# A change to a kernel

A Trainium2 kernel in Tile for eight cores. Each change is traced through the code before it is run; then its result is given, and at the end why.

## The inputs

From the reference program:

~~~python
kernel_name = 'mk_vit_tower_d1_tok_img2048_r4_05d85d'
~~~

The reference program's inputs, by name, type and shape, before any split over the cores:

~~~text
x: bfloat16 [32, 64, 64, 2]
L0_tok_A: bfloat16 [64, 64, 64, 2]
L0_tok_B: bfloat16 [64, 64, 2]
L0_tok_log_dt: bfloat16 [64, 1]
L0_attn_wq: bfloat16 [512, 512]
L0_attn_wk: bfloat16 [512, 512]
L0_attn_wv: bfloat16 [512, 512]
L0_attn_wo: bfloat16 [512, 512]
L0_attn_fq1_w: bfloat16 [32, 32]
L0_attn_fq1_b: bfloat16 [32]
L0_attn_fq2_w: bfloat16 [32, 32]
L0_attn_fq2_b: bfloat16 [32]
L0_attn_fk1_w: bfloat16 [32, 32]
L0_attn_fk1_b: bfloat16 [32]
L0_attn_fk2_w: bfloat16 [32, 32]
L0_attn_fk2_b: bfloat16 [32]
L0_attn_norm_w: bfloat16 [32]
L0_ffn_gate_w: bfloat16 [512, 32]
L0_ffn_w_gate: bfloat16 [32, 512, 192]
L0_ffn_w_up: bfloat16 [32, 512, 192]
L0_ffn_w_down: bfloat16 [32, 192, 512]
~~~

## The kernel

This version passes the check below. Parts that the changes do not touch are left out, as marked.

~~~python
from contextlib import ExitStack
from concourse import bass, mybir
from concourse.masks import make_identity
from concourse.kernels.custom_comms.mesh import tile_mesh_alltoall_device, tile_mesh_allgather_device
F32 = mybir.dt.float32
F32R = mybir.dt.float32r
F16 = mybir.dt.float16
BF = mybir.dt.bfloat16
I32 = mybir.dt.int32
ALU = mybir.AluOpType
AF = mybir.ActivationFunctionType
AX = mybir.AxisListType
PSUM = bass.MemoryType.PSUM
DRAM = bass.MemoryType.DRAM
RG = [list(range(8))]
ALL8 = ("core_a", "core_b", "hbm")
NH = 8
EPS = 1e-5
def input_shard_spec():
    return {
        "x": (None, ALL8, None, None),
        "L0_tok_A": (ALL8, None, None, None),
        "L0_tok_B": (ALL8, None, None),
        "L0_tok_log_dt": (ALL8, None),
    }
def _exp_fp32(nc, pool, out, x, n):
    V = nc.vector
    ki = pool.tile([128, n], I32, name="exp_ki")
    kf = pool.tile([128, n], F32, name="exp_kf")
    r = pool.tile([128, n], F32, name="exp_r")
    q = pool.tile([128, n], F32, name="exp_q")
# ... lines 32 to 39 left out
    r2 = pool.tile([128, n], F32, name="exp_r2")
    q2 = pool.tile([128, n], F32, name="exp_q2")
# ... lines 42 to 51 left out
def kernel(tc, ins, outs):
    nc = tc.nc
    V, S, G, PE = nc.vector, nc.scalar, nc.gpsimd, nc.tensor
    out = outs[0]
    pid = nc.vector.partition_id()
    with (
        tc.tile_pool(name="const", bufs=1) as cp,
        tc.tile_pool(name="attw", bufs=1) as awp,
        tc.tile_pool(name="dram", bufs=1, space=DRAM) as dp,
        tc.tile_pool(name="wts", bufs=7) as wp,
        tc.tile_pool(name="mid", bufs=1) as mp,
    ):
        dt = cp.tile([128, NH], F32, name="dt")
        send = mp.tile([128, 8, 8, 4, 4], F32, name="send")
        recv = mp.tile([128, 8, 8, 4, 4], F32, name="recv")
        wqT = awp.tile([128, 4, 512], BF, name="wqT")
        wkT = awp.tile([128, 4, 512], BF, name="wkT")
        wvT = awp.tile([128, 4, 512], BF, name="wvT")
        woT = awp.tile([128, 4, 4, 128], BF, name="woT")
        fT = awp.tile([128, 4, 128], BF, name="fT")
        fb = awp.tile([128, 4], F32, name="fb")
        fbq = awp.tile([128, 1], F32, name="fbq")
        nw = awp.tile([128, 1], F32, name="nw")
        gw = awp.tile([128, 4, 32], F32, name="gw")
        epst = cp.tile([128, 1], F32, name="epst")
        V.memset(epst[:], EPS)
        warm = cp.tile([128, 1], F32, name="warm")
        S.activation(warm[:], epst[:], AF.Abs_reciprocal_sqrt)
        wz = cp.tile([128, 512], BF, name="wz")
        V.memset(wz[:], 0.0)
        idf = cp.tile([128, 128], F32, name="idf")
        idb = cp.tile([128, 128], BF, name="idb")
        make_identity(nc, idb[:])
        make_identity(nc, idf[:])
        id16 = cp.tile([128, 128], F16, name="id16")
        G.tensor_copy(id16[:], idf[:])
        id2 = cp.tile([128, 128], F16, name="id2")
        G.tensor_scalar(id2[:], idf[:], 2.0, None, ALU.mult)
        idn = cp.tile([128, 128], F16, name="idn")
        G.tensor_scalar(idn[:], idf[:], -1.0, None, ALU.mult)
        with tc.tile_pool(name="ssm", bufs=1) as sp:
            ldt = sp.tile([128, NH], BF, name="ldt")
            nc.sync.dma_start(out=ldt[:], in_=ins["L0_tok_log_dt"].rearrange("h o -> o h").to_broadcast([128, NH]))
            a_raw = sp.tile([128, NH, 64, 2], BF, name="a_raw")
# ... lines 96 to 98 left out
            b_raw = sp.tile([8, 64, 2], BF, name="b_raw")
            nc.scalar.dma_start(out=b_raw[:], in_=ins["L0_tok_B"][:, :, :])
            c_raw = sp.tile([128, 2, 64, 2], BF, name="c_raw")
# ... lines 102 to 105 left out
            wo_nat = sp.tile([128, 4, 512], BF, name="wo_nat")
            for nm in ("wq", "wk", "wv"):
                wnat[nm] = sp.tile([128, 4, 512], BF, name=nm + "_nat")
                nc.sync.dma_start(out=wnat[nm][:], in_=ins["L0_attn_" + nm].rearrange("(c p) d -> p c d", p=128))
            nc.sync.dma_start(out=wo_nat[:], in_=ins["L0_attn_wo"].rearrange("(p b) d -> p b d", b=4))
            f_nat = sp.tile([32, 4, 32], BF, name="f_nat")
            fb_raw = sp.tile([32, 4], BF, name="fb_raw")
            nw_raw = sp.tile([32, 1], BF, name="nw_raw")
# ... lines 114 to 117 left out
            gw_raw = sp.tile([128, 4, 32], BF, name="gw_raw")
            nc.sync.dma_start(out=gw_raw[:], in_=ins["L0_ffn_gate_w"].rearrange("(p b) e -> p b e", b=4))
            GR = range(2)
            def t16(nm, g, bufs=1):
                return sp.tile([128, 4, 128], F16, name=f"{nm}{g}", bufs=bufs)
            Bm = [sp.tile([128, 4, 128], BF, name=f"Bm{g}") for g in GR]
            BT = [sp.tile([128, 4, 128], BF, name=f"BT{g}") for g in GR]
# ... lines 125 to 130 left out
            ldf = sp.tile([128, NH], F32, name="ldf")
            V.tensor_copy(ldf[:], ldt[:])
            _exp_fp32(nc, sp, dt[:], ldf[:], NH)
            hf = sp.tile([128, NH], F32, name="hf")
            V.tensor_scalar(hf[:], dt[:], 0.5, None, ALU.mult)
            h2f = sp.tile([128, NH], F32, name="h2f")
            V.tensor_tensor(h2f[:], hf[:], hf[:], ALU.mult)
            h3f = sp.tile([128, NH], F32, name="h3f")
            V.tensor_tensor(h3f[:], h2f[:], hf[:], ALU.mult)
            h4f = sp.tile([128, NH], F32, name="h4f")
            V.tensor_tensor(h4f[:], h2f[:], h2f[:], ALU.mult)
            with tc.tile_pool(name="ps_s", bufs=1, space=PSUM) as pp:
                pa = [pp.tile([128, 4, 128], F32, name=f"pa{g}") for g in GR]
                pb = [pp.tile([128, 4, 128], F32, name=f"pb{g}") for g in GR]
                pc = [pp.tile([128, 4, 128], F32, name=f"pc{g}") for g in GR]
                trp = pp.tile([128, 8, 128], BF, name="trp")
                smp = pp.tile([128, 2, 256], F32, name="smp")
                def half(t):
                    return t[:].rearrange("p a b -> p (a b)")[:, 0:256].rearrange("p (h m) -> p h m", m=64)
                def bch(t, g):
                    return t[:, 4 * g:4 * g + 4].unsqueeze(2).to_broadcast([128, 4, 128])
                def keep_warm(ps, n):
                    for _ in range(n):
                        PE.matmul(ps, wz[:, 0:128], wz[:])
# ... lines 155 to 161 left out
                for g in GR:
# ... lines 163 to 168 left out
                    S.copy(b2t[:], pb[g][:])
                    B2.append(b2)
                    B2T.append(b2t)
                    hi_, p0, p1t = t16("HI", g), t16("P0", g), t16("P1T", g)
                    h2i = t16("H2I", g)
# ... lines 174 to 178 left out
                    V.tensor_tensor(p1t[:], p0[:], h2i[:], ALU.add)
                    HI.append(hi_)
                    P1T.append(p1t)
                R2, Q, QT = [], [], []
                for g in GR:
                    for j in range(4):
                        PE.matmul(pa[g][:, j, :], B2T[g][:, j, :], B2[g][:, j, :])
                    for j in range(4):
                        PE.matmul(pb[g][:, j, :], id16[:], id16[:], start=True, stop=False)
                        PE.matmul(pb[g][:, j, :], HI[g][:, j, :], BT[g][:, j, :], start=False, stop=False)
                        PE.matmul(pb[g][:, j, :], B2[g][:, j, :], P1T[g][:, j, :], start=False, stop=True)
                    for j in range(4):
                        PE.matmul(pc[g][:, j, :], id16[:], id16[:], start=True, stop=False)
                        PE.matmul(pc[g][:, j, :], HI[g][:, j, :], Bm[g][:, j, :], start=False, stop=False)
                        PE.matmul(pc[g][:, j, :], P1T[g][:, j, :], B2[g][:, j, :], start=False, stop=True)
                    r2, q, qt = t16("R2", g), t16("Q", g), t16("QT", g)
                    V.tensor_tensor(r2[:], pa[g][:], bch(h4f, g), ALU.mult)
                    S.copy(qt[:], pb[g][:])
                    S.copy(q[:], pc[g][:])
                    R2.append(r2)
                    Q.append(q)
                    QT.append(qt)
                for g in GR:
                    nth, ntl = t16("NTh", g), t16("NTl", g)
                    ntf = sp.tile([128, 4, 128], F32, name=f"NTf{g}")
# ... lines 204 to 207 left out
                    G.tensor_tensor(ntl[:], ntf[:], nth[:], ALU.subtract)
                    NTh.append(nth)
                    NTl.append(ntl)
                X, XT = [], []
                for g in GR:
                    for j in range(4):
                        PE.matmul(pa[g][:, j, :], id16[:], Q[g][:, j, :], start=True, stop=False)
                        PE.matmul(pa[g][:, j, :], QT[g][:, j, :], R2[g][:, j, :], start=False, stop=True)
                    for j in range(4):
                        PE.matmul(pb[g][:, j, :], id16[:], QT[g][:, j, :], start=True, stop=False)
                        PE.matmul(pb[g][:, j, :], R2[g][:, j, :], QT[g][:, j, :], start=False, stop=True)
                    x_, xt_ = t16("X", g), t16("XT", g)
                    S.copy(x_[:], pa[g][:])
                    V.tensor_copy(xt_[:], pb[g][:])
                    X.append(x_)
                    XT.append(xt_)
                Res = []
                for g in GR:
                    for j in range(4):
                        o = pc[g][:, j, :]
                        PE.matmul(o, id16[:], id16[:], start=True, stop=False)
                        PE.matmul(o, idn[:], X[g][:, j, :], start=False, stop=False)
                        PE.matmul(o, NTh[g][:, j, :], X[g][:, j, :], start=False, stop=False)
                        PE.matmul(o, NTl[g][:, j, :], X[g][:, j, :], start=False, stop=True)
                    r_ = t16("Res", g)
                    S.activation(r_[:], pc[g][:], AF.Copy, scale=2.0)
                    Res.append(r_)
                D1T = []
                for g in GR:
# ... lines 237 to 239 left out
                    S.activation(d_[:], pa[g][:], AF.Copy, scale=0.5)
                    D1T.append(d_)
                def evac_embed(ps, nm, g):
                    hi, lo = t16(nm + "h", g, 2), t16(nm + "l", g, 2)
                    L, R = slice(0, 64), slice(64, 128)
                    S.copy(hi[:, :, L], ps)
                    V.tensor_tensor(lo[:, :, L], ps, hi[:, :, L], ALU.subtract)
                    V.tensor_scalar(hi[L, :, R], hi[R, :, L], -1.0, None, ALU.mult)
                    G.tensor_copy(hi[R, :, R], hi[L, :, L])
                    S.activation(lo[L, :, R], lo[R, :, L], AF.Copy, scale=-1.0)
                    G.tensor_copy(lo[R, :, R], lo[L, :, L])
                    return hi, lo
                Ah, Al, Th, Tl = [None] * 2, [None] * 2, [None] * 2, [None] * 2
                L = slice(0, 64)
                for g in GR:
                    psA, psT = half(pc[g]), half(pb[g])
                    for j in range(4):
                        PE.matmul(psT[:, j, :], X[g][:, j, :], id2[:, L], start=True, stop=False)
                        PE.matmul(psT[:, j, :], idn[:], id16[:, L], start=False, stop=False)
                        PE.matmul(psT[:, j, :], Res[g][:, j, :], XT[g][:, j, L], start=False, stop=False)
                        PE.matmul(psT[:, j, :], Res[g][:, j, :], D1T[g][:, j, L], start=False, stop=True)
                    for j in range(4):
                        PE.matmul(psA[:, j, :], id2[:], X[g][:, j, L], start=True, stop=False)
                        PE.matmul(psA[:, j, :], idn[:], id16[:, L], start=False, stop=False)
                        PE.matmul(psA[:, j, :], XT[g][:, j, :], Res[g][:, j, L], start=False, stop=False)
                        PE.matmul(psA[:, j, :], D1T[g][:, j, :], Res[g][:, j, L], start=False, stop=True)
                    Th[g], Tl[g] = evac_embed(psT, "T", g)
                    Ah[g], Al[g] = evac_embed(psA, "A", g)
                bde = sp.tile([8, 2, 64], BF, name="bde")
                cde = sp.tile([128, 2, 2, 64], BF, name="cde")
                bv = sp.tile([128, NH], F16, name="bv")
                Yh = [sp.tile([128, 4, 8, 4, 4], F16, name=f"Yh{g}") for g in GR]
                Yl = [sp.tile([128, 4, 8, 4, 4], F16, name=f"Yl{g}") for g in GR]
# ... lines 273 to 287 left out
                def x_init(g, t_h, t_l):
                    xp = pc[g][:].rearrange("p a b -> p (a b)")[:, 0:4]
                    for j in range(4):
                        b_ = bv[:, 4 * g + j:4 * g + j + 1]
                        PE.matmul(xp[:, j:j + 1], t_h[:, j, :], b_, start=True, stop=False)
                        PE.matmul(xp[:, j:j + 1], t_l[:, j, :], b_, start=False, stop=False)
                        PE.matmul(xp[:, j:j + 1], id16[:], b_, start=False, stop=True)
                    x0 = sp.tile([128, 4], F32, name=f"x0{g}")
                    V.tensor_tensor(x0[:], xp, hf[:, 4 * g:4 * g + 4], ALU.mult)
                    V.tensor_copy(Xch[g][:, :, 0], x0[:])
                    V.tensor_tensor(Xcl[g][:, :, 0], x0[:], Xch[g][:, :, 0], ALU.subtract)
                def y_step(src, dst, A_h, A_l, g):
                    yp = smp[:, g, :].rearrange("p (b h m) -> p b h m", b=2, h=4)
                    for k, b in enumerate(src):
                        for j in range(4):
                            o = yp[:, k, j, :].rearrange("p (r c) -> p r c", r=8)
                            PE.matmul(o, A_h[:, j, :], Yh[g][:, j, :, b, :], start=True, stop=False)
                            PE.matmul(o, A_l[:, j, :], Yh[g][:, j, :, b, :], start=False, stop=False)
                            PE.matmul(o, A_h[:, j, :], Yl[g][:, j, :, b, :], start=False, stop=True)
                    for k, b in enumerate(dst):
                        o = yp[:, k].rearrange("p h (r c) -> p h r c", r=8)
                        S.copy(Yh[g][:, :, :, b, :], o)
                        V.tensor_tensor(Yl[g][:, :, :, b, :], o, Yh[g][:, :, :, b, :], ALU.subtract)
                def x_step(s0, n, d0, T_h, T_l, g):
                    xp = pc[g][:].rearrange("p a b -> p (a b)")[:, 0:128].rearrange("p (h m) -> p h m", h=4)
                    for j in range(4):
                        o = xp[:, j, 0:n]
                        PE.matmul(o, T_h[:, j, :], Xch[g][:, j, s0:s0 + n], start=True, stop=False)
                        PE.matmul(o, T_h[:, j, :], Xcl[g][:, j, s0:s0 + n], start=False, stop=False)
                        PE.matmul(o, T_l[:, j, :], Xch[g][:, j, s0:s0 + n], start=False, stop=True)
                    S.copy(Xch[g][:, :, d0:d0 + n], xp[:, :, 0:n])
                    V.tensor_tensor(Xcl[g][:, :, d0:d0 + n], xp[:, :, 0:n], Xch[g][:, :, d0:d0 + n], ALU.subtract)
                def square(g, want_a=True):
                    psA, psT = half(pa[g]), half(pb[g])
                    ah, al, th, tl = Ah[g], Al[g], Th[g], Tl[g]
# ... lines 323 to 335 left out
                    if want_a:
                        Ah[g], Al[g] = evac_embed(psA, "A", g)
                    return ah, al, th, tl
                def transpose_w(nm, b2):
                    dst = {"wq": wqT, "wk": wkT, "wv": wvT}[nm]
                    src = wnat[nm]
                    for b in (2 * b2, 2 * b2 + 1):
                        for dc in range(4):
                            PE.transpose(trp[:, (b % 2) * 4 + dc, :], src[:, dc, b::4], idb[:])
                    S.copy(dst[:, 2 * b2, :], trp[:, 0:4, :].rearrange("p a d -> p (a d)"))
                    V.tensor_copy(dst[:, 2 * b2 + 1, :], trp[:, 4:8, :].rearrange("p a d -> p (a d)"))
                def prep_f():
                    G.memset(fT[:], 0.0)
                    fps = trp[:].rearrange("p a d -> p (a d)")
                    for i in range(4):
                        PE.transpose(fps[0:32, i * 32:i * 32 + 32], f_nat[:, i, :], idb[0:32, 0:32])
                    for g in range(4):
                        P = slice(32 * g, 32 * g + 32)
                        V.tensor_copy(fT[P, :, P], fps[0:32, 0:128].rearrange("p (i d) -> p i d", i=4))
                        G.tensor_copy(fb[P, :], fb_raw[:])
                        G.tensor_copy(nw[P, :], nw_raw[:])
                    G.tensor_copy(gw[:], gw_raw[:])
                    G.tensor_scalar(fbq[:], fb[:, 0:1], 32 ** -0.5, None, ALU.mult)
                prep_bc()
                for s in range(7):
                    for g in GR:
# ... lines 362 to 365 left out
                        elif s == 1:
                            y_step((0, 1), (2, 3), ah, al, g)
                        else:
                            n = 1 << (s - 2)
                            x_step(0, n, n, th, tl, g)
# ... lines 371 to 377 left out
                for g in GR:
                    for j in range(4):
                        ps = pa[g][:, j, :]
                        yh = Yh[g][:, j].rearrange("p r b c -> p (r b c)")
                        yl = Yl[g][:, j].rearrange("p r b c -> p (r b c)")
                        PE.matmul(ps, Xch[g][:, j, :], yh, start=True, stop=False)
                        PE.matmul(ps, Xch[g][:, j, :], yl, start=False, stop=False)
                        last_k = PE.matmul(ps, Xcl[g][:, j, :], yh, start=False, stop=True)
                    for q in range(2):
                        h = 4 * g + 2 * q
                        src = pa[g][:, 2 * q:2 * q + 2, :].rearrange("p h (r x) -> p h r x", r=8)
                        dst = send[:, :, h:h + 2].rearrange("p r h b c -> p h r (b c)")
                        if q:
                            last_v = V.tensor_copy(dst, src)
                        else:
                            last_s = S.copy(dst, src)
                tile_mesh_alltoall_device(
                    tc, recv[:].rearrange("p s h b c -> p s (h b c)"), send[:].rearrange("p r h b c -> p r (h b c)"),
                    replica_groups=RG)
                with tc.issue_after(last_k.ins), tc.issue_after(last_s.ins), tc.issue_after(last_v.ins):
                    flat = "p a d -> p (a d)"
                    tr = [trp[:].rearrange(flat)] + [x[:].rearrange(flat).bitcast(BF) for x in (pc[0], pb[0], pb[1])]
                    for b2 in range(2):
                        for b in range(2):
                            for dc in range(4):
                                o = (4 * b + dc) * 128
                                PE.transpose(tr[b2][:, o:o + 128], wnat["wv"][:, dc, 2 * b2 + b::4], idb[:])
                        (V.tensor_copy if b2 else S.copy)(wvT[:, 2 * b2:2 * b2 + 2, :].rearrange("p b d -> p (b d)"), tr[b2])
                    for b2 in range(2):
                        for b in range(2):
                            for g in range(4):
                                o = (4 * b + g) * 128
                                PE.transpose(tr[2 + b2][:, o:o + 128], wo_nat[:, 2 * b2 + b, g * 128:g * 128 + 128], idb[:])
                        (V.tensor_copy if b2 else S.copy)(
                            woT[:, 2 * b2:2 * b2 + 2].rearrange("p b g d -> p (b g d)"), tr[2 + b2])
                    keep_warm(smp[:].rearrange("p a b -> p (a b)"), 4)
        onef = cp.tile([128, 128], F32, name="onef")
        G.memset(onef[:], 1.0)
        onem = cp.tile([128, 128], F32, name="onem")
        G.memset(onem[:], 1.0 / 512.0)
        oner = cp.tile([128, 128], F32R, name="oner")
        G.tensor_copy(oner[:], onem[:])
        oneh = cp.tile([128, 2], F32, name="oneh")
        G.memset(oneh[:], 0.5 / 128.0)
        oneb = cp.tile([128, 128], BF, name="oneb")
        G.tensor_copy(oneb[:], onef[:])
        trif = cp.tile([128, 128], F32, name="trif")
        G.affine_select(out=trif[:], in_=onef[:], compare_op=ALU.is_gt, fill=0.0, base=0,
                        pattern=[[1, 128]], channel_multiplier=-1)
        trib = cp.tile([128, 128], BF, name="trib")
        G.tensor_copy(trib[:], trif[:])
        mask = cp.tile([128, 64], F32, name="mask")
        for hb in range(2):
            G.affine_select(out=mask[hb * 64:hb * 64 + 64, :], in_=onef[hb * 64:hb * 64 + 64, 0:64],
                            compare_op=ALU.is_ge, fill=0.0, base=0, pattern=[[1, 64]], channel_multiplier=-1)
        blkf = cp.tile([128, 128], F32, name="blkf")
        G.memset(blkf[:], 0.0)
        for g in range(4):
            G.memset(blkf[32 * g:32 * g + 32, 32 * g:32 * g + 32], 1.0 / 32.0)
        blkr = cp.tile([128, 128], F32R, name="blkr")
        G.tensor_copy(blkr[:], blkf[:])
        ltt = cp.tile([128, 8, 8], F32, name="ltt")
        G.memset(ltt[:], 0.0)
        for r in range(1, 8):
            G.memset(ltt[:, r, 0:r], 1.0)
        ltm = cp.tile([128, 8], F32, name="ltm")
        V.tensor_copy(ltm[:], ltt[:].rearrange("p r s -> p (r s)")[:, bass.ds(pid * 8, 8)])
        def load_pair(j):
            g_ = wp.tile([128, 2, 4, 192], BF, name="wg")
            u_ = wp.tile([128, 2, 4, 192], BF, name="wu")
            d_ = wp.tile([128, 3, 512], BF, name="wd")
            e2 = slice(2 * j, 2 * j + 2)
            nc.sync.dma_start(out=g_[:], in_=ins["L0_ffn_w_gate"][e2].rearrange("e (p k) i -> p e k i", k=4))
            nc.sync.dma_start(out=u_[:], in_=ins["L0_ffn_w_up"][e2].rearrange("e (p k) i -> p e k i", k=4))
            wd = ins["L0_ffn_w_down"]
            nc.sync.dma_start(out=d_[:, 0:2, :], in_=wd[e2, 0:128, :].rearrange("e p d -> p e d"))
            for e in range(2):
                nc.sync.dma_start(out=d_[64 * e:64 * e + 64, 2, :], in_=wd[2 * j + e, 128:192, :])
            w3 = wp.tile([128, 2, 4, 128], BF, name="w3")
            for i, w_ in enumerate((g_, u_)):
                G.tensor_copy(w3[:, i].rearrange("p k (e c) -> p k e c", e=2), w_[:, :, :, 128:192].rearrange("p e k c -> p k e c"))
            return g_, u_, d_, w3
        def rv(t, b0, b1):
            return recv[:].rearrange("p s h b c -> p b c (s h)")[:, b0:b1, 2 * t:2 * t + 2, :]
        h2 = [mp.tile([128, 4, 128], F32, name=f"h2_{t}") for t in range(2)]
        h2b = [mp.tile([128, 4, 128], F16, name=f"h2b_{t}") for t in range(2)]
        xb = mp.tile([128, 4, 256], BF, name="xb")
        lg = mp.tile([128, 2, 32], F32, name="lg")
        rsh = mp.tile([128, 2], F32, name="rsh")
        top = mp.tile([128, 2, 8], F32, name="top")
        rep = mp.tile([128, 2, 32], F32, name="rep")
        nmax = mp.tile([128, 2], F32, name="nmax")
        wt = mp.tile([128, 2, 32], F32, name="wt")
        inn = mp.tile([128, 2, 32], F32, name="inn")
        mb = mp.tile([128, 2, 32], BF, name="mb")
        wsum = mp.tile([128, 2], F32, name="wsum")
        cnt = mp.tile([128, 32], F32, name="cnt")
        call = mp.tile([128, 8, 32], F32, name="call")
        base = mp.tile([128, 32], F32, name="base")
        cl = mp.tile([128, 32, 8], F32, name="cl")
        pos = mp.tile([128, 2, 32], F32, name="pos")
        wtb = mp.tile([128, 2, 32], BF, name="wtb")
        wT = mp.tile([32, 256], BF, name="wT")
        ex = mp.tile([128, 2, 32], F32, name="ex")
        EARLY = 5
        SPLIT = 5
        HOLD = 7
        TT = (slice(0, 128), slice(128, 256))
        ALLT = slice(0, 256)
        with (
            tc.tile_pool(name="moe0", bufs=1) as ep0,
            tc.tile_pool(name="ps_f", bufs=2, space=PSUM) as pf,
            ExitStack() as stack,
        ):
# ... lines 492 to 494 left out
            def gate_up_mm(j, T):
                if j not in weights:
                    weights[j] = load_pair(j)
                wg_, wu_, _, w3_ = weights[j]
                n = T.stop - T.start
                for ch in range(3):
                    gu = cur_pf[turn[0] % len(cur_pf)].tile([128, 2, 256], F32, name="gu")
                    turn[0] += 1
                    for i, ww in enumerate((wg_, wu_)):
                        for b in range(4):
                            st = dict(start=b == 0, stop=b == 3)
                            w_ = ww[:, ch, b, 0:128] if ch < 2 else w3_[:, i, b, :]
                            PE.matmul(gu[:, i, 0:n], w_, xb[:, b, T], **st)
                    yield ch, gu[:, :, 0:n]
            early = {}
            with tc.tile_pool(name="att", bufs=1) as ap, tc.tile_pool(name="ps_w", bufs=6, space=PSUM) as pw:
                def ln1_mean(t):
                    lnp = pw.tile([128, 512], F32, name="w")
                    mean = lnp[:, 0:128].rearrange("p (c i) -> p c i", c=2)
                    for b in range(4):
                        PE.matmul(mean, onem[:], rv(t, b, b + 1)[:, 0], start=b == 0, stop=b == 3)
                    xc = ap.tile([128, 4, 128], F32, name="xc", bufs=2)
                    x2 = ap.tile([128, 4, 128], F32R, name="x2", bufs=2)
                    for q in range(2):
                        B = slice(2 * q, 2 * q + 2)
                        V.tensor_tensor(xc[:, B].rearrange("p b (c i) -> p b c i", c=2), rv(t, 2 * q, 2 * q + 2),
                                        mean.unsqueeze(1).to_broadcast([128, 2, 2, 64]), ALU.subtract)
                        S.activation(x2[:, B], xc[:, B], AF.Square)
                    return xc, x2
                def ln1_norm(xc, x2):
                    lnp = pw.tile([128, 512], F32, name="w")
                    for b in range(4):
                        PE.matmul(lnp[:, 0:128], oner[:], x2[:, b], start=b == 0, stop=b == 3)
                    rs = ap.tile([128, 128], F32, name="rs", bufs=2)
                    S.activation(rs[:], lnp[:, 0:128], AF.Abs_reciprocal_sqrt, bias=epst[:])
                    xn = ap.tile([128, 4, 128], F32, name="xn", bufs=2)
                    xh = ap.tile([128, 4, 128], BF, name="xh", bufs=2)
                    xl = ap.tile([128, 4, 128], BF, name="xl", bufs=2)
                    for q in range(2):
                        B = slice(2 * q, 2 * q + 2)
                        V.tensor_tensor(xn[:, B], xc[:, B], rs[:].unsqueeze(1).to_broadcast([128, 2, 128]), ALU.mult)
                        S.copy(xh[:, B], xn[:, B])
                    for q in range(2):
                        B = slice(2 * q, 2 * q + 2)
                        V.tensor_tensor(xl[:, B], xn[:, B], xh[:, B], ALU.subtract)
                    return xh, xl
                def proj(wT, xh, xl):
                    ps = pw.tile([128, 512], F32, name="w")
                    for i, x_ in enumerate((xh, xl)):
                        for b in range(4):
                            for g in range(4):
                                PE.matmul(ps[:, g * 128:g * 128 + 128], wT[:, b, g * 128:g * 128 + 128], x_[:, b],
                                          start=i + b + g == 0, stop=i + b + g == 7)
                    qh = ap.tile([128, 512], BF, name="qh", bufs=2)
                    ql = ap.tile([128, 512], BF, name="ql", bufs=2)
                    S.copy(qh[:], ps[:])
                    V.tensor_tensor(ql[:], ps[:], qh[:], ALU.subtract)
                    return qh, ql
                def fmap(i0, qh, ql):
                    p1 = pw.tile([128, 512], F32, name="w")
                    p2 = pw.tile([128, 512], F32, name="w")
                    for i, pt in ((i0, p1), (i0 + 1, p2)):
                        PE.matmul(pt[:], fT[:, i, :], qh[:], start=True, stop=False)
                        PE.matmul(pt[:], fT[:, i, :], ql[:], start=False, stop=True)
                    q1 = ap.tile([128, 512], F32, name="q1", bufs=2)
                    if i0 == 0:
                        S.activation(q1[:], p1[:], AF.Identity, bias=fbq[:], scale=32 ** -0.5)
                    else:
                        S.activation(q1[:], p1[:], AF.Identity, bias=fb[:, i0:i0 + 1])
                    fin = ap.tile([128, 4, 128], F32, name=f"fin{i0}", bufs=2)
                    V.scalar_tensor_tensor(fin[:].rearrange("p a b -> p (a b)"), p2[:],
                                           fb[:, i0 + 1:i0 + 2], q1[:], ALU.add, ALU.mult)
                    return fin
                def vproj(xh, xl):
                    ps = pw.tile([128, 512], F32, name="w")
                    for b in range(4):
                        PE.matmul(ps[:], xh[:, b], wvT[:, b, :], start=b == 0, stop=False)
                    for b in range(4):
                        PE.matmul(ps[:], xl[:, b], wvT[:, b, :], start=False, stop=b == 3)
                    v = ap.tile([128, 512], F32, name="v", bufs=2)
                    S.copy(v[:], ps[:])
                    return v
                def warm_up(n):
                    wps = pw.tile([128, 512], F32, name="w")
                    for _ in range(n):
                        PE.matmul(wps[:], wz[:, 0:128], wz[:])
                def scores(qf, kf):
                    sm = ap.tile([128, 4, 4, 64], F32, name="sm", bufs=2)
                    sps = [pw.tile([128, 512], F32, name="w") for i in range(4)]
# ... lines 584 to 590 left out
                    for r in range(4):
                        V.tensor_tensor(sm[:, r], sps[r], mask[:].unsqueeze(1).to_broadcast([128, 4, 64]), ALU.mult)
                    return sm
                def attend(sm, v, pool_, tag):
                    ops = [pool_.tile([128, 512], F32, name=tag) for i in range(2)]
                    ops = [x[:, 0:256].rearrange("p (g i) -> p g i", g=4) for x in ops]
                    for g in range(4):
                        for r in range(4):
                            hd = (g * 4 + r) * 32
                            for bb in range(2):
                                P = slice(64 * bb, 64 * bb + 64)
                                PE.matmul(ops[bb][32 * r:32 * r + 32, g, :], v[P, hd:hd + 32], sm[P, r, g, :])
                    o2s = []
                    for bb in range(2):
                        o2 = ap.tile([128, 256], F32R, name="o2", bufs=4)
                        S.activation(o2[:], ops[bb].rearrange("p g i -> p (g i)"), AF.Square)
                        o2s.append(o2)
                    return ops, o2s
                def rms(ops, o2s):
                    msp = pw.tile([128, 512], F32, name="w")
                    for bb in range(2):
                        PE.matmul(msp[:, 256 * bb:256 * bb + 256], blkr[:], o2s[bb][:])
                    rr = ap.tile([128, 2, 4, 64], F32, name="rr", bufs=2)
                    S.activation(rr[:].rearrange("p b g i -> p (b g i)"), msp[:], AF.Abs_reciprocal_sqrt, bias=epst[:])
                    onh = ap.tile([128, 4, 2, 64], F16, name="onh", bufs=2)
                    onl = ap.tile([128, 4, 2, 64], F16, name="onl", bufs=2)
                    on = ap.tile([128, 4, 2, 64], F32, name="on", bufs=2)
# ... lines 618 to 620 left out
                    for bb in range(2):
                        V.tensor_tensor(onl[:, :, bb, :], on[:, :, bb, :], onh[:, :, bb, :], ALU.subtract)
                    return onh, onl
                def wo_res(t, onh, onl):
                    wps = pw.tile([128, 512], F32, name="w")
                    for i, o_ in enumerate((onh, onl)):
                        for b in range(4):
                            for g in range(4):
# ... lines 629 to 636 left out
                def ln2_mean(t):
                    stp = pw.tile([128, 512], F32, name="w")
                    mean = stp[:, 0:128]
                    for b in range(4):
                        PE.matmul(mean, onem[:], h2[t][:, b], start=b == 0, stop=b == 3)
                    xf = ap.tile([128, 4, 128], F32, name="xf", bufs=2)
                    y2 = ap.tile([128, 4, 128], F32R, name="y2", bufs=2)
                    for q in range(2):
                        B = slice(2 * q, 2 * q + 2)
                        V.tensor_tensor(xf[:, B], h2[t][:, B], mean.unsqueeze(1).to_broadcast([128, 2, 128]), ALU.subtract)
                        S.activation(y2[:, B], xf[:, B], AF.Square)
                    return xf, y2
                def ln2_norm(t, xf, y2, busy=lambda n: None):
                    stp = pw.tile([128, 512], F32, name="w")
# ... lines 651 to 655 left out
                    rs2 = ap.tile([128, 128], F32, name="rs2", bufs=2)
                    S.activation(rs2[:], var, AF.Abs_reciprocal_sqrt, bias=epst[:])
                    busy(3)
                    V.tensor_copy(lg[:, t, :], lgp)
                    V.max(top[:, t, :], lg[:, t, :])
                    V.match_replace(rep[:, t, :], top[:, t, :], lg[:, t, :], -3.0e38)
                    V.tensor_tensor(mb[:, t, :], rep[:, t, :], lg[:, t, :], ALU.not_equal)
                    V.tensor_tensor(xb[:, :, TT[t]], xf[:], rs2[:].unsqueeze(1).to_broadcast([128, 4, 128]), ALU.mult)
                    PE.matmul(vT, rs2[:], oneh[:])
                    V.tensor_copy(rsh[:, t:t + 1], vT[:, 0:1])
                    V.tensor_scalar(nmax[:, t:t + 1], top[:, t, 0:1], rsh[:, t:t + 1], -1.0, ALU.mult, ALU.mult)
                def gate_a():
                    gpt = pw.tile([128, 512], F32, name="w")
                    gps = gpt[:, 0:128].rearrange("p (a e) -> p a e", a=4)
                    PE.matmul(gps[:, 2, :], oneb[:], mb[:, 0, :], start=True, stop=False)
                    PE.matmul(gps[:, 2, :], oneb[:], mb[:, 1, :], start=False, stop=True)
                    PE.matmul(gps[:, 0, :], trib[:], mb[:, 0, :])
                    PE.matmul(gps[:, 1, :], trib[:], mb[:, 1, :], start=True, stop=False)
                    PE.matmul(gps[:, 1, :], oneb[:], mb[:, 0, :], start=False, stop=True)
                    V.tensor_copy(cnt[:], gps[:, 2, :])
                    V.tensor_copy(inn[:], gps[:, 0:2, :])
# ... lines 677 to 687 left out
                        V.tensor_scalar(wt[:, t, :], wt[:, t, :], wsum[:, t:t + 1], None, ALU.mult)
                def gate_b():
                    V.tensor_tensor(cl[:], call[:].rearrange("p r e -> p e r"),
                                    ltm[:].unsqueeze(1).to_broadcast([128, 32, 8]), ALU.mult)
                    V.tensor_reduce(base[:], cl[:], AX.X, ALU.add)
                    V.tensor_tensor(pos[:], inn[:], base[:].unsqueeze(1).to_broadcast([128, 2, 32]), ALU.add)
                    V.scalar_tensor_tensor(wtb[:], pos[:], 1024.0, wt[:], ALU.is_lt, ALU.mult)
                def gate_c():
                    wtt = pw.tile([128, 512], F32, name="w")
                    wtp = wtt[:].bitcast(BF)[0:32, 0:256]
                    for t in range(2):
                        PE.transpose(wtp[:, 128 * t:128 * t + 128], wtb[:, t, :], idb[:])
                    V.tensor_copy(wT[:], wtp)
                with tc.manual_schedule(engines={mybir.EngineType.PE, mybir.EngineType.DVE, mybir.EngineType.Activation}):
                    c0 = ln1_mean(0)
                    warm_up(2)
                    x0 = ln1_norm(*c0)
                    c1 = ln1_mean(1)
                    warm_up(1)
                    q0 = proj(wqT, *x0)
                    x1 = ln1_norm(*c1)
                    k0 = proj(wkT, *x0)
                    v0 = vproj(*x0)
                    qf0 = fmap(0, *q0)
                    kf0 = fmap(2, *k0)
                    q1 = proj(wqT, *x1)
                    sm0 = scores(qf0, kf0)
                    k1 = proj(wkT, *x1)
                    a0 = attend(sm0, v0, pf, "gu")
                    v1 = vproj(*x1)
                    on0 = rms(*a0)
                    qf1 = fmap(0, *q1)
                    kf1 = fmap(2, *k1)
                    wo_res(0, *on0)
                    sm1 = scores(qf1, kf1)
                    dummy = pf.tile([128, 2, 256], F32, name="gu")
                    def busy(n):
                        for _ in range(n):
                            PE.matmul(dummy[:].rearrange("p a b -> p (a b)"), wz[:, 0:128], wz[:])
# ... lines 727 to 731 left out
                    def early_chunks():
                        for j in range(EARLY):
                            gs = ep0.tile([128, 3, 2, 128], BF, name="gs", bufs=EARLY)
                            early[j] = gs
                            for ch, gu in gate_up_mm(j, TT[0]):
                                (V.tensor_copy if ch == 1 else S.copy)(gs[:, ch], gu)
                                yield
                    chunks = early_chunks()
                    def fill(n):
                        for _ in range(n):
                            next(chunks, None)
# ... lines 743 to 757 left out
            ep = stack.enter_context(tc.tile_pool(name="moe", bufs=1))
            wbA = ep.tile([128, 32, 256], BF, name="wbA")
            wbM = ep.tile([128, 16, 256], BF, name="wbM")
            wdr = dp.tile([32, 256], BF, name="wdr")
            with (
                tc.tile_pool(name="ps_acc", bufs=1, space=PSUM) as accp,
                tc.tile_pool(name="ps_f2", bufs=3, space=PSUM) as pf2,
            ):
                H0, H1 = slice(0, 256), slice(256, 512)
                acc = [[(slice(0, 512), accp.tile([128, 512], F32, name="acc0"))],
                       [(H0, accp.tile([128, 256], F32, name="acc1a")), (H1, accp.tile([128, 256], F32, name="acc1b"))]]
                cur_pf = [pf2]
                def send_w():
                    nc.sync.dma_start(out=wdr[:], in_=wT[:])
                    for q in range(2):
                        d = load_w(q)
                    return d
                def load_w(q):
                    nc.sync.dma_start(out=wbA[:, 8 * q:8 * q + 8, :],
                                      in_=wdr[8 * q:8 * q + 8, :].unsqueeze(0).to_broadcast([128, 8, 256]))
                    for e in range(2):
                        d = nc.sync.dma_start(
                            out=wbM[64 * e:64 * e + 64, 4 * q:4 * q + 4, :],
                            in_=wdr[8 * q + e:8 * q + 8:2, :].unsqueeze(0).to_broadcast([64, 4, 256]))
                    return d
                def gate_up(j, T):
                    n = T.stop - T.start
                    res = []
                    for ch, gu in gate_up_mm(j, T):
                        sg = ep.tile([128, n], BF, name=f"sg{n}", bufs=3)
                        S.activation(sg[:], gu[:, 0, :], AF.Silu)
                        a0 = ep.tile([128, n], BF, name=f"a0{n}", bufs=3 * (2 * EARLY if n == 128 else 4))
                        V.tensor_tensor(a0[:], sg[:], gu[:, 1, :], ALU.mult)
                        res.append(a0[:])
                    return res
                def early_act(j):
                    gs = early[j]
                    sg = ep.tile([128, 3, 128], BF, name="sge", bufs=2)
                    S.activation(sg[:], gs[:, :, 0, :], AF.Silu)
                    a0 = ep.tile([128, 3, 128], BF, name="a0e", bufs=EARLY)
                    V.tensor_tensor(a0[:], sg[:], gs[:, :, 1, :], ALU.mult)
                    return [a0[:, ch] for ch in range(3)]
                def weigh(j, T, a0s):
                    n = T.stop - T.start
                    acts = []
                    for ch in range(3):
                        a_ = ep.tile([128, n], BF, name=f"act{n}", bufs=6 + 3 * (HOLD - SPLIT) if n == 256 else 6 + 3 * SPLIT)
                        wsel = wbM[:, j, T] if ch == 2 else wbA[:, 2 * j + ch, T]
                        V.tensor_tensor(a_[:], a0s[ch], wsel, ALU.mult)
                        acts.append(a_)
                    return acts
                def down(j, T, acts, skip_b=False, only_b=False, last=False):
                    n = T.stop - T.start
                    for ch in range(3):
                        for q in range(n // 128):
                            t = T.start // 128 + q
                            for k, (cols, ac) in enumerate(acc[t]):
                                if (t, k) == (1, 1) and not skip_b or (t, k) != (1, 1) and not only_b:
                                    PE.matmul(ac[:], acts[ch][:, q * 128:q * 128 + 128], weights[j][2][:, ch, cols],
                                              start=False, stop=last and ch == 2)
                def emit(t, k):
                    cols, ac = acc[t][k]
                    n = cols.stop - cols.start
                    o_sb = ep.tile([128, n], BF, name=f"o_sb{t}_{cols.start}")
                    S.copy(o_sb[:, 0:n // 2], ac[:, 0:n // 2])
                    V.tensor_copy(o_sb[:, n // 2:n], ac[:, n // 2:n])
                    ot = ep.tile([128, 8, n], BF, name=f"o_all{t}_{cols.start}")
                    tile_mesh_allgather_device(tc, ot[:], o_sb[:], "R p f -> S p R f", replica_groups=RG)
                    nc.sync.dma_start(
                        out=out.rearrange("c h l -> (c h) l").rearrange("(r t p) l -> p r t l", r=8, t=2)[:, :, t, cols],
                        in_=ot[:])
                pend = []
                last_d = send_w()
                for t in range(2):
                    for b in range(4):
                        for cols, ac in acc[t]:
                            P = slice(cols.start // 4, cols.stop // 4)
                            PE.matmul(ac[:, b::4], h2b[t][:, b, :], id16[:, P], start=b == 0, stop=False)
                cur_pf[:] = [pf2, pf, pf2, pf, pf2]
                turn[0] = 0
                order = stack.enter_context(ExitStack())
                order.enter_context(tc.issue_after(last_d.ins))
                for j in range(EARLY):
                    pend.append((j, TT[0], early_act(j)))
                    pend.append((j, TT[1], gate_up(j, TT[1])))
                jobs = [(j, ALLT) for j in range(EARLY, 16 - SPLIT)]
                jobs += [(j, TT[t]) for t in range(2) for j in range(16 - SPLIT, 16)]
                held = []
                def drain_one():
                    pj, pT, a0s = pend.pop(0)
                    acts = weigh(pj, pT, a0s)
                    hold = pj >= 16 - HOLD and pT != TT[0]
                    if hold:
                        held.append((pj, pT, acts))
                    down(pj, pT, acts, skip_b=hold, last=pj == 15)
                    if pj == 15:
                        emit(*((0, 0) if pT == TT[0] else (1, 0)))
                for n, (j, T) in enumerate(jobs):
                    pend.append((j, T, gate_up(j, T)))
                    if j in (7, 8) and T == ALLT:
                        load_w(j - 5)
                    if n >= 1:
                        for _ in range(2 if n < EARLY + 2 else 9):
                            if len(pend) > 2:
                                drain_one()
                while pend:
                    drain_one()
                for pj, pT, acts in held:
                    down(pj, pT, acts, only_b=True, last=pj == 15)
                emit(1, 1)
~~~

## The check

Each version is built for the chip and then run in the instruction-level simulator with its race detector on. The run must end, and the outputs must be finite and agree with the reference within bounds. A version can fail by a data race, a semaphore race, a deadlock, NaN or inf, wrong values, a read of memory that it has not written, or a refusal by the build. The simulator fills memory that was never written with NaN and refuses most reads of bytes that still belong to an earlier tile. Tile gives a tile its slot at its first write; tiles of one tag take their slots in the order in which the code first writes them, while other ready work may be reordered; a deadlock over slots is found when the kernel is built.

## Change 1, to the kernel above

~~~diff
--- before.py
+++ after.py
@@ -442,6 +442,7 @@
             G.memset(ltt[:, r, 0:r], 1.0)
         ltm = cp.tile([128, 8], F32, name="ltm")
         V.tensor_copy(ltm[:], ltt[:].rearrange("p r s -> p (r s)")[:, bass.ds(pid * 8, 8)])
+        second_half = []
         def load_pair(j):
             g_ = wp.tile([128, 2, 4, 192], BF, name="wg")
             u_ = wp.tile([128, 2, 4, 192], BF, name="wu")
@@ -454,8 +455,10 @@
             for e in range(2):
                 nc.sync.dma_start(out=d_[64 * e:64 * e + 64, 2, :], in_=wd[2 * j + e, 128:192, :])
             w3 = wp.tile([128, 2, 4, 128], BF, name="w3")
-            for i, w_ in enumerate((g_, u_)):
-                G.tensor_copy(w3[:, i].rearrange("p k (e c) -> p k e c", e=2), w_[:, :, :, 128:192].rearrange("p e k c -> p k e c"))
+            with tc.issue_after(second_half[0].ins):
+                for i, w_ in enumerate((g_, u_)):
+                    G.tensor_copy(w3[:, i].rearrange("p k (e c) -> p k e c", e=2),
+                                  w_[:, :, :, 128:192].rearrange("p e k c -> p k e c"))
             return g_, u_, d_, w3
         def rv(t, b0, b1):
             return recv[:].rearrange("p s h b c -> p b c (s h)")[:, b0:b1, 2 * t:2 * t + 2, :]
@@ -700,6 +703,8 @@
                     V.tensor_copy(wT[:], wtp)
                 with tc.manual_schedule(engines={mybir.EngineType.PE, mybir.EngineType.DVE, mybir.EngineType.Activation}):
                     c0 = ln1_mean(0)
+                    mark = ap.tile([128, 1], F32, name="mark")
+                    second_half.append(G.tensor_copy(mark[:], c0[0][:, 0, 0:1]))
                     warm_up(2)
                     x0 = ln1_norm(*c0)
                     c1 = ln1_mean(1)
@@ -837,31 +842,37 @@
                 turn[0] = 0
                 order = stack.enter_context(ExitStack())
                 order.enter_context(tc.issue_after(last_d.ins))
-                for j in range(EARLY):
-                    pend.append((j, TT[0], early_act(j)))
-                    pend.append((j, TT[1], gate_up(j, TT[1])))
                 jobs = [(j, ALLT) for j in range(EARLY, 16 - SPLIT)]
                 jobs += [(j, TT[t]) for t in range(2) for j in range(16 - SPLIT, 16)]
                 held = []
-                def drain_one():
-                    pj, pT, a0s = pend.pop(0)
-                    acts = weigh(pj, pT, a0s)
-                    hold = pj >= 16 - HOLD and pT != TT[0]
-                    if hold:
-                        held.append((pj, pT, acts))
-                    down(pj, pT, acts, skip_b=hold, last=pj == 15)
-                    if pj == 15:
-                        emit(*((0, 0) if pT == TT[0] else (1, 0)))
-                for n, (j, T) in enumerate(jobs):
-                    pend.append((j, T, gate_up(j, T)))
-                    if j in (7, 8) and T == ALLT:
-                        load_w(j - 5)
-                    if n >= 1:
-                        for _ in range(2 if n < EARLY + 2 else 9):
-                            if len(pend) > 2:
-                                drain_one()
-                while pend:
-                    drain_one()
-                for pj, pT, acts in held:
-                    down(pj, pT, acts, only_b=True, last=pj == 15)
-                emit(1, 1)
+                def drain(n):
+                    ready = []
+                    for _ in range(n):
+                        if pend:
+                            pj, pT, a0s = pend.pop(0)
+                            acts = weigh(pj, pT, a0s)
+                            ready.append((pj, pT, acts))
+                    return ready
+                def finish(ready):
+                    for pj, pT, acts in ready:
+                        hold = pj >= 16 - HOLD and pT != TT[0]
+                        if hold:
+                            held.append((pj, pT, acts))
+                        down(pj, pT, acts, skip_b=hold, last=pj == 15)
+                        if pj == 15:
+                            emit(*((0, 0) if pT == TT[0] else (1, 0)))
+                with tc.manual_schedule(engines={mybir.EngineType.PE, mybir.EngineType.DVE, mybir.EngineType.Activation}):
+                    for j in range(EARLY):
+                        pend.append((j, TT[0], early_act(j)))
+                        pend.append((j, TT[1], gate_up(j, TT[1])))
+                    for n, (j, T) in enumerate(jobs):
+                        ready = drain(0 if n == 0 else 2 if n < 5 else max(0, len(pend) - 1))
+                        pend.append((j, T, gate_up(j, T)))
+                        if j in (7, 8) and T == ALLT:
+                            load_w(j - 5)
+                        finish(ready)
+                    while pend:
+                        finish(drain(1))
+                    for pj, pT, acts in held:
+                        down(pj, pT, acts, only_b=True, last=pj == 15)
+                    emit(1, 1)
~~~

### Trace

1. Hunks in order.
   - `second_half = []` is a new Python list.
   - In `load_pair`, the two `G.tensor_copy` into `w3` go under `tc.issue_after(second_half[0].ins)`. Tags wg, wu, wd and w3 are unchanged (`bufs=7`).
   - After `ln1_mean(0)` a new [128, 1] F32 tile `mark` is written by GpSimd from `c0[0]`, which is the tile `xc`.
   - The final loop is rewritten. The early pushes move down and now run inside `tc.manual_schedule` over PE, DVE and Activation. `drain_one` is split into `drain(n)` (the weighing) and `finish` (down and emit). In each trip the drain now precedes `gate_up`, with counts 0, then 2 for n below 5, then `len(pend) - 1`. Among the tags touched are `a0128`, `a0256`, `act128`, `act256`, the `gu` PSUM tiles and `acc`.

2. Is `second_half[0]` filled before the first `load_pair`? The printed call is `weights[j] = load_pair(j)` inside `gate_up_mm`. It is reached from the generator `early_chunks`, which advances only through `fill`, and that is defined well after `c0 = ln1_mean(0)`. `second_half.append(...)` is the statement pair right after `c0`. Lines 492 to 494 are left out, ahead of `gate_up_mm`; `weights` and `turn` have no other printed definition. No printed line calls `load_pair` early.

3. Are the `mark` operands legal? `G.tensor_copy(mark[:], c0[0][:, 0, 0:1])` reads `xc` in SBUF and writes SBUF, so GpSimd is not near PSUM. `xc[:, 0]` is written by the q=0 `V.tensor_tensor` in `ln1_mean`, so the bytes exist, and Tile sets the wait. `mark` is never read, and 4 bytes per partition is negligible space. The copies to `w3` gain an edge to an earlier instruction of their own engine, which points backwards in program order. That closes it.

4. Does the early phase fit its slots under a fixed order?
   - `early_act` makes one `a0e` per j: 5 tiles, `bufs=EARLY`, which is 5.
   - `gate_up(j, TT[1])` makes 3 `a0128` per j: 15 tiles against `3 * 2 * EARLY` = 30.
   - After this `pend` holds 10 entries: (0,T0), (0,T1), ..., (4,T0), (4,T1). No wait for an `a0e` or `a0128` slot arises here.

5. The jobs are j = 5..10 with ALLT (n = 0..5), then 11..15 with T0 (n = 6..10), then 11..15 with T1 (n = 11..15). The first trips run as follows.
   - n=0: drain 0, `gate_up(5, ALLT)` writes `a0256` tiles 1 to 3. `pend` = 11.
   - n=1: drain 2 takes (0,T0), (0,T1); `gate_up(6)` writes tiles 4 to 6. `pend` = 10.
   - n=2: drain takes j=0's successors (1,T0), (1,T1); `gate_up(7)` writes tiles 7 to 9. `pend` = 9.
   - n=3: drain takes (2,T0), (2,T1); `gate_up(8)` writes tiles 10 to 12. `pend` = 8.
   - n=4: drain takes (3,T0), (3,T1); `gate_up(9)` wants tiles 13 to 15.

6. How many `a0256` slots are there? The line is `bufs=3 * (2 * EARLY if n == 128 else 4)`, so for n = 256 it is 12. Tile 13 needs the slot of tile 1, which is (5, ch 0). Who reads tile 1 last? `V.tensor_tensor(a_[:], a0s[ch], wsel, ALU.mult)` in `weigh(5, ...)`. That comes only when the entry for j=5 is popped. After the n=4 drain, `pend` is (4,T0), (4,T1), 5, 6, 7, 8, so j=5 is still unpopped.

7. When is j=5 weighed? At n=5 the count is `max(0, 7 - 1)` = 6, which takes (4,T0), (4,T1), 5, 6, 7, 8. That is after `gate_up(9)` in the code.

8. Does the order of code bind here? Both the write of tile 13, `V.tensor_tensor(a0[:], sg[:], gu[:, 1, :], ALU.mult)`, and the reads in `weigh(5, ...)` are VectorE instructions, and DVE is named in the new `manual_schedule`. With the written order kept on DVE, the write of tile 13 waits for a release that needs a later instruction of the same queue. The Trainium skill gives VectorE's queue as strict FIFO, so nothing behind the blocked instruction can pass it. The wait is a cycle.

9. The version before needs a check, because it also ran ahead. There n=1 to n=5 each drain two entries after `gate_up`, so by n=5 the early entries are just gone, and `gate_up(9)` and `gate_up(10)` precede `weigh(5)` in the code too: 18 `a0256` tiles against 12. That loop stood outside any printed `manual_schedule`. `weigh(5)` writes `act256`, another tag, with inputs `a0s` and `wbA`/`wbM` already available, so it was ready work that could be ordered before tile 13. Its release did not depend on code position. The count is therefore consistent with a passing kernel, and the fixed order is what removes the escape.

10. Could the other slots release tile 1 some other way? `a0256` is read only in `weigh`; `down` reads `acts`. The only reader of tile 1 is the stuck multiply, so no path is left.

11. Remaining places, briefly.
   - `act256` at n=5: j = 5, 6, 7, 8 give 12 tiles before `finish`; `bufs` is `6 + 3 * (HOLD - SPLIT)` = 12, so this fits exactly.
   - `wd` with 7 slots: j=7 (n=2) needs slot 0, whose reader `down(0, T1)` is in n=1's finish. j=10 (n=5) needs slot 3, finished at n=4. j=11 (n=6) needs slot 4, finished at n=5. At the end held j = 9, 10 plus 11..15 make 7. None of these blocks.
   - `order` under `last_d.ins` touches only the sync queue, as before.
   - In trips with drain first, `acts` of one trip are used by `finish` in that same trip, after `gate_up`. The bytes are written by `weigh`, before the read.

12. Weighing: steps 2, 3, 4 and 11 close. The one failure is `a0256`, whose 13th tile, first written at n=4 in `gate_up(9, ALLT)`, waits on `weigh(5)`, placed at n=5 behind it on the same ordered engine. It does not depend on timing, and slots are assigned at build, so the build should report a deadlock before any value is computed. The remaining doubt is whether `manual_schedule` holds DVE strictly to the written order. Forecast: deadlock.

Verdict before the run: it deadlocks (chance of passing: 6 in 100).

### Result

The version deadlocked.

~~~text
concourse.bass_interp.DeadlockException: Deadlock detected!
Tile a0256_3083 (needed by I-3084, InstTensorTensor from kernel.py::795) is waiting for a slot of tag 'a0256' (without tag= or offset=, a tile's tag is its name) of pool 'moe' (bufs=12); all of that tag's slots are held by a0256_2802, a0256_2815, a0256_2828, a0256_2864, a0256_2877, a0256_2890, a0256_2935, a0256_2948, a0256_2961, a0256_3009, a0256_3022, a0256_3035.
Tile sg256_3176 (needed by I-3177, InstActivation from kernel.py::793) is waiting for a slot of tag 'sg256' (without tag= or offset=, a tile's tag is its name) of pool 'moe' (bufs=3); all of that tag's slots are held by sg256_3081, sg256_3094, sg256_3107.
Tile gu_3193 (needed by I-3194, InstMatmult from kernel.py::510) is waiting for a slot of tag 'gu' (without tag= or offset=, a tile's tag is its name) of pool 'ps_f2' (bufs=3); all of that tag's slots are held by gu_3072, gu_3098, gu_3167.
Tile wd_3259 (needed by I-3262, InstDMACopy from kernel.py::454) is waiting for a slot of tag 'wd' (without tag= or offset=, a tile's tag is its name) of pool 'wts' (bufs=7); all of that tag's slots are held by wd_2483, wd_2782, wd_2844, wd_2915, wd_2989, wd_3063, wd_3158.
If the tiles on a line above must be live at the same time, raise bufs= for their tag or give some of them another tag.
Core 0, ins I-3097, InstTensorTensor from kernel.py::795 deadlocked waiting for instruction I-3084, InstTensorTensor from kernel.py::795 to start in instruction I-3097
Core 0, ins I-3110, InstTensorTensor from kernel.py::795 deadlocked waiting for instruction I-3097, InstTensorTensor from kernel.py::795 to start in instruction I-3110
Core 0, ins I-3121, InstTensorTensor from kernel.py::811 deadlocked waiting for instruction I-3110, InstTensorTensor from kernel.py::795 to start in instruction I-3121
Core 0, ins I-3123, InstTensorTensor from kernel.py::811 deadlocked waiting for instruction I-3121, InstTensorTensor from kernel.py::811 to start in instruction I-3123
[cut]
~~~

## Trying a fix

Step 6 with step 8 found it: `a0256_3083` is its tile 13, wanted by DVE instruction I-3084 at line 795. The twelve listed holders are the tiles of j = 5 to 8, whose reads in `weigh` stand behind I-3084. The count in `drain(...)` must reach j = 5 before `gate_up(9, ALLT)`.

~~~diff
--- before.py
+++ after.py
@@ -867,5 +867,5 @@
                         pend.append((j, TT[1], gate_up(j, TT[1])))
                     for n, (j, T) in enumerate(jobs):
-                        ready = drain(0 if n == 0 else 2 if n < 5 else max(0, len(pend) - 1))
+                        ready = drain(0 if n == 0 else 2 if n < 4 else max(0, len(pend) - 1))
                         pend.append((j, T, gate_up(j, T)))
                         if j in (7, 8) and T == ALLT:
~~~

At n=4 `pend` holds 8 entries, so 7 are weighed, j = 5, 6, 7 among them, and nine `a0256` slots are free before `gate_up(9, ALLT)`. That trip's weighing writes 12 `act128` tiles of 21 and 9 `act256` tiles of 12. Pair 11 finds pair 4 finished at n=4, and the last seven pairs fit `wts`. `load_w(2)` still precedes the weighing of j=8. A fault hidden later in the fixed order, around `emit`, remains the main risk. Chance of passing: 85 in 100.

The patched version passed the check.

The run confirms that `n < 4` removes the deadlock and that no later fault hid behind it; the patched version was not run on a chip. The patch cures the fault. It keeps the fixed order and weighing before `gate_up`, but gives up some run-ahead: the catch-up drain moves from n=5 to n=4, so `pend` is down to two entries after n=4 instead of seven. It is not the only possible place: `bufs` of `a0256` could also be raised from 12 to 15, since `gate_up(9)` would then write tiles 13 to 15 and the n=5 drain would free twelve slots before `gate_up(10)`.

## Why change 1 failed

The rule that decides the case is that a slot's release must not need an instruction placed behind the slot's next writer on an engine kept in written order. It comes from `tc.manual_schedule` naming DVE, and the run bears it out. Before the change no printed `manual_schedule` covered this loop, so the ready `weigh(5)` could be ordered ahead of the blocked write.

On a chip. The build stops while the instructions are being ordered, so no program exists and nothing reaches a chip.

The trace in hindsight. The forecast was right, and steps 5 to 8 decided it. Recounting gives the same `pend` lengths (11, 10, 9, 8, 7), the same 18 tiles in step 9, and the same `act256` and `wd` sums in step 11.

Step 2 rests on the left-out lines 492 to 494 making no call of `load_pair`; the run raised no error there. Step 12's doubt, whether `manual_schedule` holds DVE to the written order, is settled by the message's chain of DVE instructions, each waiting for the one before it to start. The patched version passed with that order kept and the slot count unchanged, so the place of the first release was enough to decide the result.

To carry over. When a loop that runs ahead is put under a fixed engine order, count for each tag the tiles written before the first release in that order. Slots that sufficed while the scheduler could move a ready reader forward may no longer suffice.
